# A change to a kernel

A Trainium2 kernel in raw Bass. Each change is traced through the code before it is run; then its result is given, and at the end why.

## The inputs

From the reference program:

~~~python
kernel_name = 'mk_xattn_ffn_d1_seqx_r4_d5b3d6'
~~~

The reference program's inputs, by name, type and shape:

~~~text
x: float32 [4, 512, 256]
ctx_1024: float32 [4, 512, 256]
L0_xattn_wq: float32 [256, 256]
L0_xattn_wk: float32 [256, 256]
L0_xattn_wv: float32 [256, 256]
L0_xattn_wo: float32 [256, 256]
L0_ffn_w1: float32 [4, 256, 1024]
L0_ffn_b1: float32 [4, 1024]
L0_ffn_w2: float32 [4, 1024, 256]
L0_ffn_b2: float32 [4, 256]
L0_ffn_wr: float32 [256, 4]
L0_ffn_br: float32 [4]
~~~

## The kernel

This version passes the check below. Parts that the changes do not touch are left out, as marked.

~~~python
import concourse.bass as bass
from concourse import mybir
from contextlib import ExitStack
F32 = mybir.dt.float32
F32R = mybir.dt.float32r
I32 = mybir.dt.int32
U32 = mybir.dt.uint32
ACT = mybir.ActivationFunctionType
ALU = mybir.AluOpType
X = mybir.AxisListType.X
P = 128
B, L, D = 4, 512, 256
NI = L // P
DC = D // P
# ... lines 15 to 17 left out
H, E = 1024, 4
HC = H // P
EPS = 1e-5
N = B * L
TS = 256
NS = TS // P
NT = (2 * N + E * (TS - 1)) // TS
# ... lines 25 to 27 left out
ROW = D + 1 + E
NOBODY = 2 * N
COLS = {}
# ... lines 31 to 34 left out
    COLS[_name] = (_at, _at + _n)
    _at += _n
NCONST = _at
def xattn_ffn_kernel(nc, x, ctx_in, wq, wk, wv, wo, w1, b1, w2, b2, wr, br, consts, out):
    with ExitStack() as stack:
        at = [16512]
        def place(name, shape, dt=F32):
            n = 4
            for s in shape[1:]:
                n *= s
            t = nc.alloc_sbuf_tensor_at(name, shape, dt, offset=at[0])
            at[0] += (n + 31) // 32 * 32
            return t
        def sem(name):
            return stack.enter_context(nc.semaphore(name))
        rows = nc.dram_tensor("rows_by_expert", (ROWS, ROW), F32)
        out_rows = out.rearrange("b t d -> (b t) d")
        ct = place("constants", [P, NCONST])
        def const(name, rows_=P):
            a, z = COLS[name]
            return ct[0:rows_, a:z]
        w1raw = place("w1raw", [P, E, DC, H])
        w2hi = place("w2hi", [P, E, HC, D], F32R)
        w2lo = place("w2lo", [P, E, HC, D], F32R)
        b1t = place("b1t", [P, E, HC])
        table = place("tile_table", [1, 2, NT], I32)
        fillrow = place("fill_row", [1, E], I32)
        sofar = place("chosen_so_far", [P, B * NI + 1, E])
        gam = place("gelu_b1", [P, E * HC])
        gamhi = place("gelu_b1_hi", [P, E * HC], F32R)
        gamlo = place("gelu_b1_lo", [P, E * HC], F32R)
# ... lines 66 to 72 left out
        prods = place("products", [P, 2, 4, D])
        fx = place("folded_x", [P, NI, D])
        fc = place("folded_ctx", [P, NI, D])
        fct = place("folding_ctx", [P, 2, D])
        cs = place("ctx_ring", [P, 2, NI, D])
        cross = place("cross_spectrum", [P, 2, 2, D])
        cwo = place("ctx_wo", [P, DC, 2, D])
        vwo = place("value_wo", [P, DC, 2, D])
        mixt = place("mix_t", [P, DC, P])
        evens = place("even_part", [P, DC, TS])
        corr = place("corr", [P, DC, L])
        xt2 = nc.alloc_sbuf_tensor_at("xhat_t", [P, DC, L], F32, offset=at[0] - DC * L * 4)
        wv_s = place("wv_s", [P, DC, D])
        wo_s = place("wo_s", [P, DC, D])
# ... lines 87 to 93 stand in the diff
        vare = place("var_eps", [P, NI, 1])
        nmr = place("neg_mean_rstd", [P, NI, 1])
        stats2 = place("stats2", [P, NI, 6])
        mv2 = place("mean_var2", [P, NI, 2])
        rstd2 = place("rstd2", [P, NI, 1])
        vare2 = place("var_eps2", [P, NI, 1])
        nmr2 = place("neg_mean_rstd2", [P, NI, 1])
# ... lines 101 to 134 left out
        at[0] = phases
        w1hi = place("w1hi", [P, 2, DC, H], F32R)
        w1lo = place("w1lo", [P, 2, DC, H], F32R)
        start_hs = at[0]
        hs = place("hidden", [P, HC, TS])
        kb = place("row_shift", [P, E, D])
        xhi = place("xhat_hi", [P, 2, DC, TS], F32R)
        xlo = place("xhat_lo", [P, 2, DC, TS], F32R)
# ... lines 143 to 148 stand in the diff
        hlo = place("hidden_lo", [P, 2, HC, TS], F32R)
        yk = place("y_shifted", [P, NS, D])
        yg = place("y_gated", [P, 2, NS, D])
        end_b = at[0]
        at[0] = start_hs
        b2b = place("b2_all", [P, E, D])
        ck = place("gelu_b1_w2", [P, E, D])
        assert at[0] <= start_hhi
# ... lines 157 to 167 stand in the diff
        s_dfull, s_dfree = sem("bank01_full"), sem("bank01_free")
        s_b1x, s_b1t = sem("b1_transposed"), sem("b1_copied")
        s_mv, s_rstd, s_xn, s_fx, s_fc = [sem(n) for n in ("x_stats", "x_rstd", "x_normed", "x_folded", "ctx_folded")]
        s_kq, s_kev, s_prod, s_cross = [sem(n) for n in ("kq_spectra", "k_copied", "kq_products", "cross_ready")]
        s_inv, s_even, s_corr, s_ntop, s_exp6, s_mix = [sem(n) for n in
            ("inverse_ready", "even_copied", "corr_ready", "neg_max_ready", "exp6_ready", "mix_ready")]
        s_cwo, s_cwoc, s_vwo, s_vwoc, s_mt, s_mtc, s_att, s_x1 = [sem(n) for n in
            ("ctx_wo_ready", "ctx_wo_copied", "value_wo_ready", "value_wo_copied", "mix_transposed", "mix_t_copied",
             "att_ready", "x1_ready")]
        s_mv2, s_rstd2, s_xhat, s_log, s_gap, s_exg = [sem(n) for n in
            ("x1_stats", "x1_rstd", "xhat_ready", "logits_ready", "gap_ready", "exp_gap_ready")]
        s_chosen, s_pre, s_rank, s_route, s_table = [sem(n) for n in
            ("chosen_ready", "prefix_ready", "prefix_read", "route_ready", "table_ready")]
        s_scat = [sem(f"scattered{i}") for i in range(2)]
        s_blank, s_fill, s_x1out = sem("blank_ready"), sem("padding_written"), sem("x1_written")
        s_dve, s_pool = sem("vector_step"), sem("gpsimd_step")
        s_gam, s_gamhi, s_gamlo, s_ck, s_kb = [sem(n) for n in
            ("gelu_b1_ready", "gelu_b1_hi_ready", "gelu_b1_lo_ready", "c_ready", "row_shift_ready")]
        s_xg = [sem(f"tile_in{i}") for i in range(2)]
        s_tr, s_xhi, s_xlo, s_w1hi, s_w1lo = [sem(n) for n in
# ... lines 188 to 199 stand in the diff
        KF = HC // 2
        def in_pairs(eng, tile, first, last):
            pairs = (last + 1 - first) // 2
# ... lines 203 to 210 left out
        def _(sp):
            def load_x(b):
                if b >= 2:
                    sp.wait_ge(s_fx, b - 1)
                sp.dma_start(xn[:, b % 2, :, :], x[b].rearrange("(i p) d -> p i d", p=P)).then_inc(s_xin[b % 2], 16)
            def load_residual(b):
                if b >= 2:
                    sp.wait_ge(s_x1out, 16 * (b - 1))
                    sp.wait_ge(s_xhat, b - 1)
                sp.dma_start(xs[:, b % 2, :, :], x[b].rearrange("(p i) d -> p i d", p=P)).then_inc(s_xres[b % 2], 16)
            def load_ctx(b):
                if b >= 2:
# ... lines 223 to 241 stand in the diff
            sp.dma_start(wr_s[:, :, :], wr.rearrange("(c p) n -> p c n", p=P)).then_inc(s_wr, 16)
# ... lines 243 to 250 stand in the diff
                sp.dma_start(rows[a:a + TS, :].rearrange("(s p) c -> p s c", p=P), blank[:, :, :].broadcast_to((P, NS, ROW))).then_inc(s_fill, 16)
            for b in range(B):
                if b + 2 < B:
                    load_x(b + 2)
                    load_ctx(b + 2)
                sp.wait_ge(s_x1, b + 1)
# ... lines 257 to 265 stand in the diff
            for e in range(E):
                r = sp.value_load(fillrow[0:1, e:e + 1], min_val=e * REGION, max_val=e * REGION + N)
                sp.dma_start(rows[bass.ds(r, TS), :].rearrange("(s p) c -> p s c", p=P), blank[:, :, :].broadcast_to((P, NS, ROW))).then_inc(s_fill, 16)
            sp.wait_ge(s_fill, 16 * (SPARE + E))
            for r in range(2):
                sp.wait_ge(s_scat[r], 16 * 2 * NI * (B // 2))
            def load_tile(t, r, turn, first=False):
# ... lines 273 to 279 stand in the diff
            in_pairs(sp, load_tile, 2, NT - 1)
        @block.gpsimd
        def _(pool):
            n = [0]
            def step(ins):
                ins.then_inc(s_pool, 1)
                n[0] += 1
# ... lines 287 to 298 stand in the diff
                    pool.wait_ge(read, b)
                step(nc.gpsimd.tensor_scalar(v[:, :, :], src[:, :, 1:2], EPS, None, ALU.add))
                step(nc.gpsimd.tensor_tensor(r[:, :, :], v[:, :, :], mhalf[:, :, :], ALU.pow))
                step(nc.gpsimd.tensor_tensor(v[:, :, :], src[:, :, 0:1], r[:, :, :], ALU.mult))
                nc.gpsimd.tensor_scalar(m[:, :, :], v[:, :, :], -1.0, None, ALU.mult).then_inc(done, 1)
            def fold_ctx(b):
                pool.wait_ge(s_cin[b % 2], 16 * (b // 2 + 1))
                if b:
                    pool.wait_ge(s_dfull, use_of["front", b - 1, 1] + 1)
                c = cs[:, b % 2, :, :]
                step(nc.gpsimd.tensor_tensor(fct[:, :, :], c[:, 0:2, :], c[:, 2:4, :], ALU.add))
                nc.gpsimd.tensor_tensor(fc[:, 2:4, :], c[:, 0:2, :], c[:, 2:4, :], ALU.subtract)
                nc.gpsimd.tensor_tensor(fc[:, 0, :], fct[:, 0, :], fct[:, 1, :], ALU.add)
                step(nc.gpsimd.tensor_tensor(fc[:, 1, :], fct[:, 0, :], fct[:, 1, :], ALU.subtract))
                nc.gpsimd.memset(mhalf[:, :, :], -0.5).then_inc(s_fc, 1)
            def cross_spectrum(b):
                for eo in range(2):
                    pool.wait_ge(s_prod, 2 * b + eo + 1)
                    if b:
                        pool.wait_ge(s_inv, 2 * b)
                    pr = prods[:, eo, :, :]
                    if eo == 0:
                        step(nc.gpsimd.tensor_scalar(cross[:, 0, 0, :], pr[:, 1, :], const("NOTDC"), None, ALU.mult))
                        nc.gpsimd.tensor_tensor(cross[:, 0, 0, :], cross[:, 0, 0, :], pr[:, 0, :], ALU.add)
                        step(nc.gpsimd.tensor_tensor(cross[:, 0, 1, :], pr[:, 3, :], pr[:, 2, :], ALU.subtract))
                        nc.gpsimd.tensor_copy(cross[0:1, 0, 1, :], prods[0:1, 0, 1, :]).then_inc(s_cross, 1)
                    else:
                        nc.gpsimd.tensor_tensor(cross[:, 1, 0, :], pr[:, 0, :], pr[:, 1, :], ALU.add)
                        nc.gpsimd.tensor_tensor(cross[:, 1, 1, :], pr[:, 3, :], pr[:, 2, :], ALU.subtract).then_inc(s_cross, 1)
            def scatter(b):
                r = b % 2
                pool.wait_ge(s_route, b + 1)
                pool.wait_ge(s_xhat, b + 1)
                for k in range(2):
                    for i in range(NI):
                        pool.indirect_dma_start(
                            out=rows[:, :], out_offset=bass.IndirectOffsetOnAxis(ap=pos[:, b, k, i:i + 1], axis=0),
                            in_=pay[:, r, i, :], in_offset=None, bounds_check=ROWS - 1,
# ... lines 337 to 365 stand in the diff
                pool.wait_ge(s_w1hi, 2 * t + 2)
                if not first:
                    pool.wait_ge(s_h, HC * (t - 1))
                for c in range(DC):
                    nc.gpsimd.tensor_tensor(w1lo[:, r, c, :], w1raw[:, bass.ds(e, 1), c, :].rearrange("p a h -> p (a h)"),
                                            w1hi[:, r, c, :].bitcast(F32), ALU.subtract).then_inc(s_w1lo, 1)
            def add_rows(t, r, first=False):
                pool.wait_ge(s_meta, 2 * t + 2)
                if not first:
                    pool.wait_ge(s_hold, t)
# ... lines 376 to 381 left out
                nc.gpsimd.tensor_tensor(hold[:, 1:2], hold[:, 0:1], hold[:, 0:1], ALU.add).then_inc(s_hold, 1)
# ... lines 383 to 387 left out
            def tile(t, r, turn, edge=None):
                if edge != "last":
                    split_w1(t + 1, 1 - r, edge == "first")
                if edge != "first":
                    add_rows(t - 1, 1 - r, edge == "second")
# ... lines 393 to 399 stand in the diff
            tile(0, 0, 0, "first")
            tile(1, 1, 0, "second")
            in_pairs(pool, tile, 2, NT - 2)
            tile(NT - 1, (NT - 1) % 2, (NT - 1) // 2, "last")
# ... lines 404 to 406 left out
        def _(act):
            nc_act = nc.scalar.activation
            def normed(b, src, dst, r, m, ready, done):
                act.wait_ge(ready, b + 1)
                for i in range(NI):
                    last = nc_act(dst[:, i, 0:D], src[:, i, :], ACT.Identity, bias=m[:, i, :], scale=r[:, i, :])
                last.then_inc(done, 1)
            def norm_x(b):
                normed(b, xn[:, b % 2, :, :], xn[:, b % 2, :, :], rstd, nmr, s_rstd, s_xn)
# ... lines 416 to 438 stand in the diff
                                  accum_out=sum6[:, 0, c, :])
                last.then_inc(s_exp6, 1)
            def values(b):
                for c in range(DC):
                    act.wait_ge(s_cwo, 2 * b + c + 1)
                    if b:
                        act.wait_ge(s_vwo, 2 * b)
                    nc_act(cwo[:, c, :, :], ps[:, INV + c, :], ACT.Copy).then_inc(s_cwoc, 1)
                for c in range(DC):
                    act.wait_ge(s_vwo, 2 * b + c + 1)
# ... lines 449 to 454 stand in the diff
                if b >= 2:
                    act.wait_ge(s_scat[b % 2], 16 * 2 * NI * (b // 2))
                normed(b, xs[:, b % 2, :, :], pay[:, b % 2, :, :], rstd2, nmr2, s_rstd2, s_xhat)
                for k in range(2):
                    from_bank(use_of["xhat", b, k], xt2[:, k, :])
# ... lines 460 to 485 stand in the diff
                    act.wait_ge(s_h, HC * (t - 1))
                    act.wait_ge(s_w1lo, 2 * t - 2)
                for c in range(DC):
                    nc_act(w1hi[:, r, c, :], w1raw[:, bass.ds(e, 1), c, :].rearrange("p a h -> p (a h)"),
                           ACT.Copy).then_inc(s_w1hi, 1)
                nc_act(b1c[:, r, :], b1t[:, bass.ds(e, 1), :].rearrange("p a h -> p (a h)"), ACT.Copy).then_inc(s_b1c, 1)
            def split_x(t, r, first=False):
                act.wait_ge(s_tr, t + 1)
                if not first:
                    act.wait_ge(s_h, HC * (t - 1))
                nc_act(xhi[:, r, :, :], ps[:, XT, :], ACT.Copy).then_inc(s_xhi, 1)
            def gelus(t, r, first=False):
                act.wait_ge(s_b1c, t + 1)
                for h in range(HC):
                    act.wait_ge(s_h, HC * t + 2 * (h // 2) + 2)
                    if not first:
                        act.wait_ge(s_hlo, KF * (t - 1) + h // 2 + 1)
                    nc_act(hs[:, h, :], ps[:, HB + h // 2, (h % 2) * TS:(h % 2 + 1) * TS], ACT.Gelu,
                           bias=b1c[:, r, h:h + 1]).then_inc(s_gelu, 1)
# ... lines 505 to 509 left out
            act.wait_ge(s_x1, B)
# ... lines 511 to 515 left out
            tile(0, 0, 0, "first")
            in_pairs(act, tile, 1, NT - 2)
            tile(NT - 1, (NT - 1) % 2, (NT - 1) // 2, "last")
        @block.vector
        def _(dve):
            v = nc.vector
            n = [0]
            def step(ins):
                ins.then_inc(s_dve, 1)
                n[0] += 1
                dve.wait_ge(s_dve, n[0])
# ... lines 527 to 535 left out
            def stats_x(b):
                dve.wait_ge(s_xin[b % 2], 16 * (b // 2 + 1))
                moments(b, xn[:, b % 2, :, :], stats, mv, s_rstd, s_mv)
            def fold_x(b):
                dve.wait_ge(s_xn, b + 1)
                if b:
                    dve.wait_ge(s_dfull, use_of["front", b - 1, 3] + 1)
                a = xn[:, b % 2, :, :]
                step(v.tensor_tensor(fx[:, 2:4, :], a[:, 0:2, :], a[:, 2:4, :], ALU.subtract))
# ... lines 545 to 550 stand in the diff
                    dve.wait_ge(s_kev, 2 * b + eo + 1)
                    if b:
                        dve.wait_ge(s_cross, 2 * b - 1 + eo)
                    q = ps[:, QEV + 2 * eo, :].rearrange("p (r c) -> p r c", r=2)
                    v.tensor_tensor(prods[:, eo, 0:2, :], q, ks[:, eo, :, :], ALU.mult)
                    v.tensor_tensor(prods[:, eo, 2:4, :], q, ks[:, eo, ::-1, :], ALU.mult).then_inc(s_prod, 1)
            def top_lags(b):
                for c in range(DC):
                    dve.wait_ge(s_even, 2 * b + c + 1)
                    if b:
                        dve.wait_ge(s_log, b)
                    odd = ps[:, INV + c, TS:2 * TS]
                    v.tensor_tensor(corr[:, c, 0:TS], evens[:, c, :], odd, ALU.add)
                    v.tensor_tensor(corr[:, c, TS:L], evens[:, c, :], odd, ALU.subtract).then_inc(s_corr, 1)
                for c in range(DC):
                    dve.wait_ge(s_corr, 2 * b + c + 1)
# ... lines 567 to 591 left out
            def add_att(b):
# ... lines 593 to 595 left out
                v.tensor_tensor(xb, ps[:, ATT:ATT + 2, :].rearrange("p a n -> p (a n)"), xb, ALU.add).then_inc(s_x1, 1)
                dve.wait_ge(s_x1, b + 1)
                moments(b, xs[:, b % 2, :, :], stats2, mv2, s_rstd2, s_mv2)
            def choose(b):
                dve.wait_ge(s_log, b + 1)
# ... lines 601 to 607 left out
                v.tensor_tensor(gap[:, :], best[:, :, 1], best[:, :, 0], ALU.subtract).then_inc(s_gap, 1)
# ... lines 609 to 621 left out
            def route(b):
                r = b % 2
                dve.wait_ge(s_pre, b + 1)
                v.tensor_tensor(rank[:, :, :], ps[:, LOG, 64:64 + NI * E].rearrange("p (i e) -> p i e", e=E),
                                const("REGION").rearrange("p (i e) -> p i e", e=E), ALU.add).then_inc(s_rank, 1)
                dve.wait_ge(s_rank, b + 1)
# ... lines 628 to 639 left out
                step(v.tensor_tensor(gate[:, :], exg[:, :], den[:, 1, :], ALU.mult))
                v.tensor_tensor(gsplit[:, 0, :, :], onehot[:, 0, :, :], den[:, 1, :].unsqueeze(2).broadcast_to((P, NI, E)), ALU.mult)
# ... lines 642 to 648 stand in the diff
                step(v.tensor_copy(scr[:, 0, :], scri[:, 1, :]))
                tiles, ends, jump = scr[:, 0, :], scr[:, 1, :], scr[:, 2, :]
# ... lines 651 to 657 left out
                step(v.tensor_tensor(gd[:, :, :], ge[:, :, :], jump.unsqueeze(2).broadcast_to((1, E, NT)), ALU.mult))
                step(v.tensor_reduce(tbf[:, 1, :], gd[:, :, :].rearrange("p e t -> p t e"), X, ALU.add))
# ... lines 660 to 688 stand in the diff
            step(v.tensor_tensor(ck[:, :, :].rearrange(flat), ps[:, CB:CB + 2, :].rearrange("p a n -> p (a n)"),
                                 b2b[:, :, :].rearrange(flat), ALU.add))
            v.tensor_tensor(kb[:, :, :], b2b[:, :, :], ck[:, :, :], ALU.subtract)
            step(v.tensor_reduce(csum[:, :], ck[:, :, :].rearrange("p e d -> p d e"), X, ALU.add))
            v.tensor_tensor(kb[:, :, :], kb[:, :, :], csum[:, :].unsqueeze(1).broadcast_to((P, E, D)), ALU.add).then_inc(s_kb, 1)
            def split_x(t, r):
                dve.wait_ge(s_xhi, t + 1)
                v.tensor_tensor(xlo[:, r, :, :].rearrange("p c n -> p (c n)"), ps[:, XT, :],
                                xhi[:, r, :, :].rearrange("p c n -> p (c n)").bitcast(F32), ALU.subtract).then_inc(s_xlo, 1)
            def split_h(t, r, early=False):
                if not early:
                    dve.wait_ge(s_f2, 2 * t - 2)
                for q in range(KF):
                    dve.wait_ge(s_gelu, HC * t + 2 * q + 2)
                    v.tensor_copy(hhi[:, r, 2 * q:2 * q + 2, :], hs[:, 2 * q:2 * q + 2, :]).then_inc(s_hhi, 1)
                    dve.wait_ge(s_hhi, KF * t + q + 1)
                    v.tensor_tensor(hlo[:, r, 2 * q:2 * q + 2, :], hs[:, 2 * q:2 * q + 2, :],
                                    hhi[:, r, 2 * q:2 * q + 2, :].bitcast(F32), ALU.subtract).then_inc(s_hlo, 1)
            def shift_y(t, first=False):
                e = dve.value_load(table[0:1, 0, bass.ds(t, 1)], min_val=0, max_val=E - 1)
                for s in range(NS):
                    dve.wait_ge(s_f2, 2 * t + s + 1)
                    if not first:
# ... lines 712 to 732 stand in the diff
            in_pairs(dve, tile, 2, NT - 2)
            tile(NT - 1, (NT - 1) % 2, (NT - 1) // 2, "last")
            shift_y(NT - 1)
        @block.tensor
        def _(pe):
            mm = nc.tensor.matmul
# ... lines 739 to 743 left out
            def front(b):
                for src, f, ready in ((0, fc, s_fc), (1, fx, s_fx)):
                    pe.wait_ge(ready, b + 1)
                    for c in range(DC):
                        bank = take_bank(use_of["front", b, 2 * src + c])
                        w = slice(c * P, (c + 1) * P)
                        quarters = bank[:, 0:2 * P].rearrange("p (r h n) -> p r h n", r=2, h=2)
                        mm(quarters[:, :, 0, :], f[:, 0, w], const("F_AA"), start=True, stop=True)
                        mm(quarters[:, :, 1, :], f[:, 1, w], const("F_AB"), start=True, stop=True)
                        for k in range(2):
                            last = mm(bank[:, 2 * P:4 * P], f[:, 2 + k, w],
                                      const("F_B")[:, k * D:(k + 1) * D], start=(k == 0), stop=(k == 1))
                        last.then_inc(s_dfull, 1)
            def project(b):
                pe.wait_ge(s_dfree, use_of["front", b, 3] + 1)
                for eo in range(2):
                    for src, w in ((0, wk_s), (1, wq_s)):
                        bk = KEV + 2 * eo + src
                        if b:
                            if src == 1:
                                pe.wait_ge(s_prod, 2 * b - 1 + eo)
                            elif eo == 1:
# ... lines 766 to 775 stand in the diff
                                          spec[:, src, c, (2 * eo + ri) * P:(2 * eo + ri + 1) * P], w[:, c, :],
                                          start=(c == 0), stop=(c == DC - 1))
                        last.then_inc(s_kq, 1)
            def inverse(b):
# ... lines 780 to 785 stand in the diff
                        dst = ps[:, INV + c, eo * TS:(eo + 1) * TS]
                        mm(dst, cross[:, eo, 0, w], const(g0), start=True, stop=False)
                        last = mm(dst, cross[:, eo, 1, w], const(g1), start=False, stop=True)
# ... lines 789 to 796 stand in the diff
                                      cs[:, b % 2, 2 * half + k, c * P:(c + 1) * P], wo_s[:, k, :],
                                      start=(k == 0), stop=(k == 1))
                    last.then_inc(s_cwo, 1)
                for c in range(DC):
                    for d in range(DC):
                        pe.wait_ge(s_cwoc, 2 * b + d + 1)
                        last = mm(ps[:, ATT + c, :], wv_s[:, d, c * P:(c + 1) * P],
                                  cwo[:, d, :, :].rearrange("p a n -> p (a n)"), start=(d == 0), stop=(d == DC - 1))
                    last.then_inc(s_vwo, 1)
# ... lines 806 to 816 left out
            def logits(b):
                pe.wait_ge(s_xhat, b + 1)
                for c in range(DC):
                    bank = take_bank(use_of["xhat", b, c])
                    for i in range(NI):
# ... lines 822 to 828 stand in the diff
                                  start=(c == 0), stop=(c == DC - 1))
                last.then_inc(s_log, 1)
            def prefix(b):
                pe.wait_ge(s_chosen, b + 1)
                dst = ps[:, LOG, 64:64 + NI * E]
                mm(dst, const("TRI"), chosen[:, :, :].rearrange("p i e -> p (i e)"), start=True, stop=False)
# ... lines 835 to 863 stand in the diff
                dst = ps[:, CB + e // 2, (e % 2) * D:(e % 2 + 1) * D]
                for h in range(HC):
                    j = e * HC + h
                    for k, (g, w) in enumerate(((gamhi, w2hi), (gamhi, w2lo), (gamlo, w2hi))):
                        last = mm(dst, g[:, j:j + 1].broadcast_to((P, P)), w[:, e, h, :],
                                  start=(h == 0 and k == 0), stop=(h == HC - 1 and k == 2))
            last.then_inc(s_ck, 1)
            def transpose_tile(t, r, turn, first=False):
                pe.wait_ge(s_xg[r], 16 * (turn + 1))
# ... lines 873 to 879 left out
            def up(t, r, first=False):
                pe.wait_ge(s_xlo, t + 1)
                pe.wait_ge(s_w1lo, 2 * t + 2)
                for h in range(HC):
                    if not first:
                        pe.wait_ge(s_gelu, HC * (t - 1) + 2 * (h // 2) + 2)
# ... lines 886 to 915 left out
            pe.wait_ge(s_x1, B)
            tile(0, 0, 0, "first")
            pe.wait_ge(s_kb, 1)
            tile(1, 1, 0, "second")
            in_pairs(pe, tile, 2, NT - 2)
            tile(NT - 1, (NT - 1) % 2, (NT - 1) // 2, "last")
# ... lines 922 to 977 left out
~~~

## The check

Each version is built for the chip and then run in the instruction-level simulator with its race detector on. The run must end, and the outputs must be finite and agree with the reference within bounds. A version can fail by a data race, a semaphore race, a deadlock, NaN or inf, wrong values, a read of memory that it has not written, or a refusal by the build. The simulator fills memory that was never written with NaN and refuses most reads of bytes that still belong to an earlier tile.

## Change 1, to the kernel above

~~~diff
--- before.py
+++ after.py
@@ -87,7 +87,7 @@
         wr_s = place("wr_s", [P, DC, E])
         br_s = place("br_s", [P, E])
         b1rows = place("b1rows", [E * HC, P])
-        w2stage = place("w2_stage", [P, 2, D])
+        w2stage = place("w2_stage", [P, 2, 2, D])
         stats = place("stats", [P, NI, 6])
         mv = place("mean_var", [P, NI, 2])
         rstd = place("rstd", [P, NI, 1])
@@ -143,6 +143,7 @@
         b1c = place("b1_tile", [P, 2, HC])
         idt = place("tokens_tile", [P, 2, NS, 1], I32)
         gt = place("gates_tile", [P, 2, NS, 1])
+        meta = place("rows_meta", [P, 2, NS, ROW - D])
         xg = place("rows_in", [P, 2, NS, ROW])
         start_hhi = at[0]
         hhi = place("hidden_hi", [P, 2, HC, TS], F32R)
@@ -157,11 +158,12 @@
         assert max(end_a, end_b) <= nc.sbuf_usable_end
         ps = stack.enter_context(nc.psum_tensor("banks", [P, 8, L], F32))
         SPEC, KEV, QEV, KOD, INV = 0, 2, 3, 4, 6
-        ATT, LOG, CNT = 4, 2, 2
+        ATT, LOG = 4, 7
         XT, HB, YB, CB = 0, 1, 5, 6
         s_cst, s_wqk, s_wvo, s_wr, s_b1, s_b2, s_w1 = [sem(n) for n in
-            ("const_in", "wq_wk_in", "wv_wo_in", "wr_br_in", "b1_in", "b2_in", "w1_in")]
-        s_w2in, s_w2 = sem("w2_stage_in"), sem("w2_split")
+            ("rest_of_constants_in", "wq_wk_in", "wv_wo_in", "wr_br_in", "b1_in", "b2_in", "w1_in")]
+        s_fwd = sem("forward_transform_in")
+        s_w2in, s_w2hi, s_w2 = sem("w2_stage_in"), sem("w2_hi_ready"), sem("w2_split")
         s_xin = [sem(f"x_in{i}") for i in range(2)]
         s_xres = [sem(f"residual_in{i}") for i in range(2)]
         s_cin = [sem(f"ctx_in{i}") for i in range(2)]
@@ -188,12 +190,12 @@
             ("tile_transposed", "xhat_hi_ready", "xhat_lo_ready", "w1_hi_ready", "w1_lo_ready")]
         s_b1c, s_h, s_gelu, s_hhi, s_hlo, s_f2 = [sem(n) for n in
             ("b1_tile_ready", "hidden_sums", "gelu_ready", "hidden_hi_ready", "hidden_lo_ready", "expert_out")]
-        s_hold = sem("wait_step_done")
+        s_hold, s_taken = sem("wait_step_done"), sem("meta_taken")
         s_yk, s_yg, s_meta, s_add = [sem(n) for n in ("y_shifted_ready", "y_gated_ready", "meta_ready", "added")]
-        uses = [("front", 0, k) for k in range(4)]
+        uses = [("front", b, k) for b in range(2) for k in range(4)]
         for b in range(B):
-            if b + 1 < B:
-                uses += [("front", b + 1, k) for k in range(4)]
+            if b + 2 < B:
+                uses += [("front", b + 2, k) for k in range(4)]
             uses += [("xhat", b, k) for k in range(2)]
         use_of = {u: n for n, u in enumerate(uses)}
         NUSE = len(uses)
@@ -223,19 +225,15 @@
                     sp.wait_ge(s_fc, b - 1)
                     sp.wait_ge(s_cwo, 2 * (b - 1))
                 sp.dma_start(cs[:, b % 2, :, :], ctx_in[b].rearrange("(i p) d -> p i d", p=P)).then_inc(s_cin[b % 2], 16)
-            def load_w2(k):
-                if k:
-                    sp.wait_ge(s_w2, k)
-                e, h = k // 4, 2 * (k % 4)
-                sp.dma_start(w2stage[:, :, :],
-                             w2[e, h * P:(h + 2) * P, :].rearrange("(h p) d -> p h d", p=P)).then_inc(s_w2in, 16)
+            fwd = COLS["G_RE"][0]
             load_x(0)
-            sp.dma_start(ct[:, :], consts).then_inc(s_cst, 16)
             load_ctx(0)
+            sp.dma_start(ct[:, 0:fwd], consts[:, 0:fwd]).then_inc(s_fwd, 16)
             sp.dma_start(wk_s[:, :, :], wk.rearrange("(c p) n -> p c n", p=P)).then_inc(s_wqk, 16)
             sp.dma_start(wq_s[:, :, :], wq.rearrange("(c p) n -> p c n", p=P)).then_inc(s_wqk, 16)
             load_x(1)
             load_ctx(1)
+            sp.dma_start(ct[:, fwd:NCONST], consts[:, fwd:NCONST]).then_inc(s_cst, 16)
             sp.dma_start(wv_s[:, :, :], wv.rearrange("(c p) n -> p c n", p=P)).then_inc(s_wvo, 16)
             sp.dma_start(wo_s[:, :, :], wo.rearrange("(c p) n -> p c n", p=P)).then_inc(s_wvo, 16)
             sp.dma_start(b1rows[:, :], b1.rearrange("e (h p) -> (e h) p", p=P)).then_inc(s_b1, 16)
@@ -243,8 +241,6 @@
             sp.dma_start(br_s[:, :], br.partition_broadcast(P)).then_inc(s_wr, 16)
             load_residual(0)
             load_residual(1)
-            for k in range(4):
-                load_w2(k)
             sp.wait_ge(s_blank, 2)
             for k in range(SPARE):
                 a = E * REGION + k * TS
@@ -257,9 +253,6 @@
                 sp.dma_start(out[b].rearrange("(p i) d -> p i d", p=P), xs[:, b % 2, :, :]).then_inc(s_x1out, 16)
                 if b + 2 < B:
                     load_residual(b + 2)
-                if b < 3:
-                    for k in range(4 * b + 4, 4 * b + 8):
-                        load_w2(k)
             sp.wait_ge(s_x1, B)
             sp.dma_start(b2b[:, :, :], b2.partition_broadcast(P)).then_inc(s_b2, 16)
             sp.wait_ge(s_table, 1)
@@ -273,7 +266,7 @@
                 a = sp.value_load(table[0:1, 1, bass.ds(t, 1)], min_val=0, max_val=ROWS - TS)
                 if not first:
                     sp.wait_ge(s_tr, t - 1)
-                    sp.wait_ge(s_meta, 2 * t - 2)
+                    sp.wait_ge(s_taken, t - 1)
                 sp.dma_start(xg[:, r, :, :], rows[bass.ds(a, TS), :].rearrange("(s p) c -> p s c", p=P)).then_inc(s_xg[r], 16)
             load_tile(0, 0, 0, True)
             load_tile(1, 1, 0, True)
@@ -287,12 +280,6 @@
                 pool.wait_ge(s_pool, n[0])
             def load_w1(e):
                 pool.dma_start(w1raw[:, e, :, :], w1[e].rearrange("(c p) h -> p c h", p=P)).then_inc(s_w1, 16)
-            def split_w2(k):
-                pool.wait_ge(s_w2in, 16 * (k + 1))
-                e, h = k // 4, 2 * (k % 4)
-                step(nc.gpsimd.tensor_copy(w2hi[:, e, h:h + 2, :], w2stage[:, :, :]))
-                nc.gpsimd.tensor_tensor(w2lo[:, e, h:h + 2, :], w2stage[:, :, :], w2hi[:, e, h:h + 2, :].bitcast(F32),
-                                        ALU.subtract).then_inc(s_w2, 1)
             def rsqrt(b, src, v, r, m, ready, done, read):
                 pool.wait_ge(ready, b + 1)
                 if b:
@@ -337,29 +324,30 @@
                             oob_is_err=True).then_inc(s_scat[r], 16)
             step(nc.gpsimd.memset(mhalf[:, :, :], -0.5))
             step(nc.gpsimd.memset(hold[:, :], 0.0))
-            load_w1(0)
             fold_ctx(0)
             rsqrt(0, mv, vare, rstd, nmr, s_mv, s_rstd, s_xn)
+            load_w1(0)
+            fold_ctx(1)
+            rsqrt(1, mv, vare, rstd, nmr, s_mv, s_rstd, s_xn)
+            load_w1(1)
             step(nc.gpsimd.memset(blank[:, :, :], 0.0))
             nc.gpsimd.memset(blank[:, :, D:D + 1].bitcast(I32), NOBODY).then_inc(s_blank, 1)
             nc.gpsimd.memset(sofar[:, 0, :], 0.0).then_inc(s_blank, 1)
-            fold_ctx(1)
-            rsqrt(1, mv, vare, rstd, nmr, s_mv, s_rstd, s_xn)
-            load_w1(1)
+            pool.wait_ge(s_cst, 16)
             cross_spectrum(0)
             for b in range(B):
-                if b < 2:
+                if b + 1 < B:
+                    cross_spectrum(b + 1)
+                if b + 2 < B:
                     load_w1(b + 2)
-                for k in range(4 * b, 4 * b + 4):
-                    split_w2(k)
-                    if k % 4 == 1:
-                        rsqrt(b, mv2, vare2, rstd2, nmr2, s_mv2, s_rstd2, s_xhat)
-                        if b + 1 < B:
-                            cross_spectrum(b + 1)
-                if b + 2 < B:
                     rsqrt(b + 2, mv, vare, rstd, nmr, s_mv, s_rstd, s_xn)
                     fold_ctx(b + 2)
-                scatter(b)
+                if b == B - 1:
+                    scatter(b - 1)
+                rsqrt(b, mv2, vare2, rstd2, nmr2, s_mv2, s_rstd2, s_xhat)
+                if 0 < b < B - 1:
+                    scatter(b - 1)
+            scatter(B - 1)
             last_token = pool.to_reg(N - 1)
             def split_w1(t, r, first=False):
                 e = pool.value_load(table[0:1, 0, bass.ds(t, 1)], min_val=0, max_val=E - 1)
@@ -393,7 +381,6 @@
             pool.wait_ge(s_x1, B)
             pool.wait_ge(s_table, 1)
             pool.wait_ge(s_w1, 16 * E)
-            split_w1(0, 0, True)
             for q in range(2):
                 pool.wait_ge(s_scat[q], 16 * 2 * NI * (B // 2))
             pool.wait_ge(s_x1out, 16 * B)
@@ -416,23 +403,36 @@
             def from_bank(use, dst):
                 act.wait_ge(s_dfull, use + 1)
                 nc_act(dst, ps[:, SPEC + use % 2, :], ACT.Copy).then_inc(s_dfree, 1)
-            def front(b):
+            def front(b, src):
                 if b:
                     act.wait_ge(s_kq, 4 * b)
-                for k in range(4):
+                for k in (2 * src, 2 * src + 1):
                     from_bank(use_of["front", b, k], spec[:, k // 2, k % 2, :])
+            def load_w2(k):
+                e, h = k // 4, 2 * (k % 4)
+                act.dma_start(w2stage[:, k % 2, :, :],
+                              w2[e, h * P:(h + 2) * P, :].rearrange("(h p) d -> p h d", p=P)).then_inc(s_w2in, 16)
+            def split_w2(k):
+                if k + 1 < 4 * E:
+                    if k:
+                        act.wait_ge(s_w2, k)
+                    load_w2(k + 1)
+                act.wait_ge(s_w2in, 16 * (k + 1))
+                e, h = k // 4, 2 * (k % 4)
+                nc_act(w2hi[:, e, h:h + 2, :], w2stage[:, k % 2, :, :], ACT.Copy).then_inc(s_w2hi, 1)
             def copy_k(b):
                 for eo in range(2):
                     act.wait_ge(s_kq, 4 * b + 2 * eo + 1)
                     if b:
                         act.wait_ge(s_prod, 2 * b - 1 + eo)
                     nc_act(ks[:, eo, :, :], ps[:, KEV + 2 * eo, :], ACT.Copy).then_inc(s_kev, 1)
-            def evens_exp(b):
+            def evens_copy(b):
                 for c in range(DC):
                     act.wait_ge(s_inv, 2 * b + c + 1)
                     if b:
                         act.wait_ge(s_corr, 2 * b - 1 + c)
                     nc_act(evens[:, c, :], ps[:, INV + c, 0:TS], ACT.Copy).then_inc(s_even, 1)
+            def exp_top(b):
                 act.wait_ge(s_ntop, b + 1)
                 for c in range(DC):
                     last = nc_act(ex6[:, c, 0:KTOP], top[:, c, 0:KTOP], ACT.Exp, bias=ntop[:, c, :],
@@ -449,6 +449,7 @@
                     if b:
                         act.wait_ge(s_att, b)
                     nc_act(vwo[:, c, :, :], ps[:, ATT + c, :], ACT.Copy).then_inc(s_vwoc, 1)
+            def copy_mix(b):
                 act.wait_ge(s_mt, b + 1)
                 nc_act(mixt[:, :, :], ps[:, INV, 0:D], ACT.Copy).then_inc(s_mtc, 1)
             def norm_x1(b):
@@ -460,26 +461,49 @@
             def exp_gap(b):
                 act.wait_ge(s_gap, b + 1)
                 nc_act(exg[:, :], gap[:, :], ACT.Exp).then_inc(s_exg, 1)
+            load_w2(0)
             norm_x(0)
+            front(0, 0)
+            front(0, 1)
+            norm_x(1)
+            copy_k(0)
+            front(1, 0)
+            front(1, 1)
             act.wait_ge(s_b1x, 1)
             nc_act(b1t[:, :, :], ps[:, INV + 1, 0:E * HC], ACT.Copy).then_inc(s_b1t, 1)
-            front(0)
-            norm_x(1)
-            copy_k(0)
-            for b in range(B):
-                evens_exp(b)
-                if b + 1 < B:
-                    front(b + 1)
-                values(b)
-                if b + 1 < B:
-                    copy_k(b + 1)
-                norm_x1(b)
-                if b + 2 < B:
-                    norm_x(b + 2)
-                exp_gap(b)
+            act.wait_ge(s_b1t, 1)
             nc_act(gam[:, :], b1t[:, :, :], ACT.Gelu).then_inc(s_gam, 1)
             act.wait_ge(s_gam, 1)
             nc_act(gamhi[:, :], gam[:, :], ACT.Copy).then_inc(s_gamhi, 1)
+            split_w2(0)
+            evens_copy(0)
+            exp_top(0)
+            k = 1
+            for b in range(B):
+                if b + 1 < B:
+                    copy_k(b + 1)
+                    split_w2(k)
+                    k += 1
+                values(b)
+                if b + 2 < B:
+                    norm_x(b + 2)
+                copy_mix(b)
+                if b + 1 < B:
+                    evens_copy(b + 1)
+                if b + 2 < B:
+                    front(b + 2, 0)
+                if b + 1 < B:
+                    exp_top(b + 1)
+                    split_w2(k)
+                    k += 1
+                if b + 2 < B:
+                    front(b + 2, 1)
+                norm_x1(b)
+                for _ in range(3 if b < B - 1 else 0):
+                    split_w2(k)
+                    k += 1
+                exp_gap(b)
+            assert k == 4 * E
             def split_w1(t, r, first=False):
                 e = act.value_load(table[0:1, 0, bass.ds(t, 1)], min_val=0, max_val=E - 1)
                 if not first:
@@ -545,6 +569,11 @@
                 step(v.tensor_tensor(a[:, 0:2, :], a[:, 0:2, :], a[:, 2:4, :], ALU.add))
                 v.tensor_tensor(fx[:, 0, :], a[:, 0, :], a[:, 1, :], ALU.add)
                 v.tensor_tensor(fx[:, 1, :], a[:, 0, :], a[:, 1, :], ALU.subtract).then_inc(s_fx, 1)
+            def split_w2(k):
+                dve.wait_ge(s_w2hi, k + 1)
+                e, h = k // 4, 2 * (k % 4)
+                v.tensor_tensor(w2lo[:, e, h:h + 2, :], w2stage[:, k % 2, :, :], w2hi[:, e, h:h + 2, :].bitcast(F32),
+                                ALU.subtract).then_inc(s_w2, 1)
             def products(b):
                 for eo in range(2):
                     dve.wait_ge(s_kq, 4 * b + 2 * eo + 2)
@@ -642,7 +671,7 @@
                 step(v.tensor_tensor(gsplit[:, 1, :, :], onehot[:, 1, :, :], gate[:, :].unsqueeze(2).broadcast_to((P, NI, E)), ALU.mult))
                 v.tensor_tensor(pay[:, r, :, D + 1:ROW], gsplit[:, 0, :, :], gsplit[:, 1, :, :], ALU.add).then_inc(s_route, 1)
             def tile_table():
-                cnt = ps[0:1, CNT, 96:96 + E]
+                cnt = ps[0:1, LOG, 96:96 + E]
                 v.tensor_scalar(scri[:, 0, :], cnt, float(TS - 1), None, ALU.add)
                 step(v.tensor_tensor(fillrow[:, :], cnt, const("REGION", 1)[:, 0:E], ALU.add))
                 step(v.tensor_scalar(scri[:, 1, :], scri[:, 0, :], 8, None, ALU.arith_shift_right))
@@ -660,29 +689,43 @@
                 step(v.scalar_tensor_tensor(tbf[:, 2, :], const("TILE", 1), float(TS), tbf[:, 1, :], ALU.mult, ALU.add))
                 v.tensor_copy(table[:, 0, :], tbf[:, 0, :])
                 v.tensor_copy(table[:, 1, :], tbf[:, 2, :]).then_inc(s_table, 1)
-            dve.wait_ge(s_cst, 16)
             v.memset(lg[:, :, :], -3.0e38)
             stats_x(0)
             fold_x(0)
             stats_x(1)
+            products(0)
             fold_x(1)
-            products(0)
             dve.wait_ge(s_blank, 2)
             dve.wait_ge(s_wr, 32)
+            dve.wait_ge(s_cst, 16)
+            top_lags(0)
+            dve.wait_ge(s_gamhi, 1)
+            v.tensor_tensor(gamlo[:, :], gam[:, :], gamhi[:, :].bitcast(F32), ALU.subtract).then_inc(s_gamlo, 1)
+            split_w2(0)
+            k = 1
             for b in range(B):
-                top_lags(b)
+                if b + 1 < B:
+                    products(b + 1)
+                if b:
+                    route(b - 1)
+                if b + 2 < B:
+                    stats_x(b + 2)
+                if b + 1 < B:
+                    split_w2(k)
+                    k += 1
+                if b + 2 < B:
+                    fold_x(b + 2)
                 add_att(b)
                 if b + 1 < B:
-                    products(b + 1)
-                if b + 2 < B:
-                    stats_x(b + 2)
+                    top_lags(b + 1)
+                    split_w2(k)
+                    k += 1
                 choose(b)
-                if b + 2 < B:
-                    fold_x(b + 2)
-                route(b)
+                for _ in range(3 if b < B - 1 else 0):
+                    split_w2(k)
+                    k += 1
+            route(B - 1)
             tile_table()
-            dve.wait_ge(s_gamhi, 1)
-            v.tensor_tensor(gamlo[:, :], gam[:, :], gamhi[:, :].bitcast(F32), ALU.subtract).then_inc(s_gamlo, 1)
             dve.wait_ge(s_ck, 1)
             dve.wait_ge(s_b2, 16)
             flat = "p e d -> p (e d)"
@@ -712,21 +755,33 @@
                         dve.wait_ge(s_yg, 2 * t - 1 + s)
                     v.tensor_tensor(yk[:, s, :], ps[:, YB + s, 0:D], kb[:, bass.ds(e, 1), :].rearrange("p a d -> p (a d)"),
                                     ALU.add).then_inc(s_yk, 1)
-            def take_meta(t, r, turn, first=False):
-                e = dve.value_load(table[0:1, 0, bass.ds(t, 1)], min_val=0, max_val=E - 1)
+            def take_in(t, r, turn, first=False):
                 dve.wait_ge(s_xg[r], 16 * (turn + 1))
                 if not first:
+                    dve.wait_ge(s_meta, 2 * t - 2)
+                v.tensor_copy(meta[:, r, :, :], xg[:, r, :, D:ROW]).then_inc(s_taken, 1)
+            def pass_meta(t, r, first=False):
+                e = dve.value_load(table[0:1, 0, bass.ds(t, 1)], min_val=0, max_val=E - 1)
+                dve.wait_ge(s_taken, t + 1)
+                if not first:
                     dve.wait_ge(s_add, 32 * (t - 1))
-                v.tensor_copy(idt[:, r, :, :], xg[:, r, :, D:D + 1].bitcast(I32)).then_inc(s_meta, 1)
-                v.tensor_copy(gt[:, r, :, :], xg[:, r, :, bass.ds(e + (D + 1), 1)]).then_inc(s_meta, 1)
+                v.tensor_copy(idt[:, r, :, :], meta[:, r, :, 0:1].bitcast(I32)).then_inc(s_meta, 1)
+                v.tensor_copy(gt[:, r, :, :], meta[:, r, :, bass.ds(e + 1, 1)]).then_inc(s_meta, 1)
             def tile(t, r, turn, edge=None):
                 if edge != "last":
+                    take_in(t + 1, 1 - r, turn + r, edge == "first")
                     split_x(t + 1, 1 - r)
                 split_h(t, r, edge in ("first", "second"))
                 if edge != "first":
                     shift_y(t - 1, edge == "second")
-                take_meta(t, r, turn, edge in ("first", "second"))
+                pass_meta(t, r, edge in ("first", "second"))
+            e = dve.value_load(table[0:1, 0, 0:1], min_val=0, max_val=E - 1)
+            for c in range(DC):
+                dve.wait_ge(s_w1hi, c + 1)
+                v.tensor_tensor(w1lo[:, 0, c, :], w1raw[:, bass.ds(e, 1), c, :].rearrange("p a h -> p (a h)"),
+                                w1hi[:, 0, c, :].bitcast(F32), ALU.subtract).then_inc(s_w1lo, 1)
             dve.wait_ge(s_kb, 1)
+            take_in(0, 0, 0, True)
             split_x(0, 0)
             tile(0, 0, 0, "first")
             tile(1, 1, 0, "second")
@@ -766,10 +821,8 @@
                                 pe.wait_ge(s_kev, 2 * b)
                             else:
                                 pe.wait_ge(s_kev, 2 * b - 1)
-                            if eo == 1:
-                                pe.wait_ge(s_x1, b)
-                            elif src == 0 and b >= 2:
-                                pe.wait_ge(s_rank, b - 1)
+                            if eo == 1 and b >= 2:
+                                pe.wait_ge(s_x1, b - 1)
                         for ri in range(2):
                             for c in range(DC):
                                 last = mm(ps[:, bk, ri * D:(ri + 1) * D],
@@ -780,6 +833,8 @@
                 pe.wait_ge(s_cross, 2 * b + 2)
                 if b:
                     pe.wait_ge(s_mtc, b)
+                if b >= 2:
+                    pe.wait_ge(s_rank, b - 1)
                 for c in range(DC):
                     w = slice(c * P, (c + 1) * P)
                     for eo, (g0, g1) in enumerate((("G_RE", "G_IE"), ("G_RO", "G_IO"))):
@@ -789,8 +844,11 @@
                     last.then_inc(s_inv, 1)
             def values(b):
                 pe.wait_ge(s_corr, 2 * b + 2)
-                pe.wait_ge(s_prod, 2 * b + 2)
-                for c in range(DC):
+                if b + 1 < B:
+                    pe.wait_ge(s_prod, 2 * b + 4)
+                for c in range(DC):
+                    if c == 1 and b:
+                        pe.wait_ge(s_rank, b)
                     for half in range(2):
                         for k in range(2):
                             last = mm(ps[:, INV + c, half * D:(half + 1) * D],
@@ -822,7 +880,7 @@
                         last = nc.tensor.transpose(bank[:, i * P:(i + 1) * P], pay[:, b % 2, i, c * P:(c + 1) * P], ident)
                     last.then_inc(s_dfull, 1)
                 pe.wait_ge(s_dfree, use_of["xhat", b, 1] + 1)
-                pe.wait_ge(s_kev, 2 * min(b + 1, B - 1) + 1)
+                pe.wait_ge(s_corr, 2 * min(b + 2, B))
                 for i in range(NI):
                     for c in range(DC):
                         last = mm(ps[:, LOG, i * E:(i + 1) * E], xt2[:, c, i * P:(i + 1) * P], wr_s[:, c, :],
@@ -835,29 +893,33 @@
                 last = mm(dst, const("ONES"), sofar[:, NI * b:NI * (b + 1), :].rearrange("p i e -> p (i e)"),
                           start=False, stop=True)
                 if b == B - 1:
-                    last = mm(ps[:, CNT, 96:96 + E], const("ONES"), sofar[:, B * NI, :], start=True, stop=True)
+                    last = mm(ps[:, LOG, 96:96 + E], const("ONES"), sofar[:, B * NI, :], start=True, stop=True)
                 last.then_inc(s_pre, 1)
+            pe.wait_ge(s_fwd, 16)
+            front(0)
+            pe.wait_ge(s_wqk, 32)
+            project(0)
+            front(1)
             pe.wait_ge(s_cst, 16)
             pe.wait_ge(s_b1, 16)
             nc.tensor.transpose(ps[:, INV + 1, 0:E * HC], b1rows[:, :], const("IDENT", E * HC)[:, 0:E * HC]).then_inc(s_b1x, 1)
-            front(0)
-            pe.wait_ge(s_wqk, 32)
-            project(0)
             pe.wait_ge(s_b1t, 1)
+            inverse(0)
             pe.wait_ge(s_wvo, 32)
             pe.wait_ge(s_wr, 32)
-            inverse(0)
             for b in range(B):
                 if b + 1 < B:
-                    front(b + 1)
+                    project(b + 1)
+                if b:
+                    prefix(b - 1)
                 values(b)
                 attend(b)
                 if b + 1 < B:
-                    project(b + 1)
+                    inverse(b + 1)
+                if b + 2 < B:
+                    front(b + 2)
                 logits(b)
-                if b + 1 < B:
-                    inverse(b + 1)
-                prefix(b)
+            prefix(B - 1)
             pe.wait_ge(s_w2, 4 * E)
             pe.wait_ge(s_gamlo, 1)
             for e in range(E):
~~~

### Trace

1. The diff, in order.
- `w2stage` grows from `[P, 2, D]` to `[P, 2, 2, D]`; a `meta` tile `[P, 2, NS, 5]` is added.
- `LOG` and the count move to PSUM bank 7; `CNT` goes. New semaphores: `s_fwd`, `s_w2hi`, `s_taken`.
- `uses` puts two fronts ahead.
- SP: constants are loaded in two parts; the `load_w2` calls leave SP; `load_tile` waits on `s_taken`.
- Pool: `split_w2` and `split_w1(0, 0, True)` leave; cross spectra, rsqrt and scatters are reordered.
- ACT: takes `load_w2` and the `w2hi` half of the split, with `s_w2in` and `s_w2hi`; its loop is reordered.
- DVE: takes the `w2lo` half (`s_w2`), `take_in`/`pass_meta`, and the first `w1lo` split (`s_w1lo`).
- PE: waits and order change around banks 2 to 7; `prefix` is delayed by one batch.

2. Space and operands. `w2stage` grows by 2 KiB per partition (2*2*256*4 = 4096 bytes against 2048), and `meta` adds 2*2*5*4 = 80 bytes. Growth is small and the total cannot be formed from the printed lines. `nc_act(w2hi..., w2stage[:, k % 2], ACT.Copy)` is an SBUF-to-SBUF ACTIVATE over 512 elements, and the DVE subtraction reads two SBUF inputs on all 128 partitions. Both are legal placements.

3. Split counts. ACT runs `split_w2(0)`, then `k` = 1 to 5 for b=0, 6 to 10 for b=1, 11 to 15 for b=2, and none for b=3. That ends at 16 = `4 * E`, as the assert asks. DVE counts 0, then 1+1+3 for each of three batches, also 16. PE's `s_w2 >= 16` can be reached.

4. Slots of `w2stage`. Does `load_w2(k + 1)` overwrite a slot in use? It writes slot (k+1)%2, last held by k-1. The line before it is `act.wait_ge(s_w2, k)`, which DVE raises after it has read slot k-1, itself after `s_w2hi >= k`. For k=1 the load of 2 goes to slot 0 after `s_w2 >= 1`; for k=14 the load of 15 goes to slot 1 after `s_w2 >= 14`. Reuse is closed.

5. Arrival in `w2stage`. Does `act.wait_ge(s_w2in, 16 * (k + 1))` prove that load k landed? Run it by hand. ACT issues `load_w2(0)` before `norm_x(0)`, incrementing `s_w2in` by 16. `split_w2(0)` has `k + 1 < 16`, and `if k:` is false, so `load_w2(1)` is issued with no wait on `s_w2in` at all. Only then comes `s_w2in >= 16`. Both DMAs may be outstanding, and both increment `s_w2in`.

6. First trip continued. Could intervening work order load 0 before load 1? Between them ACT waits on `s_rstd`, `s_dfull`, `s_kq`, `s_b1x`, `s_b1t` and `s_gam`; none comes from load 0. Elapsed time is likely long, but no semaphore records the landing. A middle trip, k=5: `s_w2 >= 5` proves loads 0 to 4 landed, a floor of 80. Load 6 is issued, then `s_w2in >= 96` is awaited with loads 5 and 6 both open. Sixteen increments from any mixture of the two meet it. For k=14, loads 14 and 15 are open at the wait for 240. Only k=15, where no further load is issued, waits for the full count 256.

7. Does one ACT queue order the two loads? The Trainium skill's DMA page says that completion is not FIFO per issuing engine, and that two in-flight DMAs sharing a semaphore let such a wait pass before the earlier one has landed; it asks for one semaphore per in-flight slot. The old SP code had `sp.wait_ge(s_w2, k)` before load k, so one load at most was open. Several neighbours with two slots use a pair: `s_xin`, `s_xres`, `s_cin`, `s_xg`, `s_scat`. `s_w2in` remains a single `sem("w2_stage_in")`. Suspicion confirmed: the wait can be met by different increments, and the ACT read of slot k%2 is then unordered with load k's write.

8. `s_w1lo` now has two incrementers. DVE adds 2 for tile 0, and Pool's `split_w1(1, ...)` adds 2 after `s_w1hi >= 4`. PE's `up(0)` first waits `s_xlo >= 1`, which DVE raises in `split_x(0, 0)` after its two `w1lo` instructions, and VectorE's queue is FIFO. ACT's `split_w1(2)` waits `s_h >= 8`, behind `up(0)`. The data is therefore ordered through `s_xlo`; yet no printed line shows whether Pool's and DVE's increments are themselves ordered, perhaps a second, weaker point of the same kind.

9. Bank 7. `inverse(b + 1)` fills banks 6 and 7; `logits(b)` writes bank 7 only after `s_corr >= 2 * min(b + 2, B)`, so DVE has read both halves, and the even copy came before that. `prefix(b - 1)` then uses columns 64 on, and `values(b)` for `c == 1` waits `s_rank >= b` before overwriting. At b=1 that is `s_rank >= 1`, raised by `route(0)`, which DVE runs at the top of batch 1. This closes.

10. Deadlock. ACT in batch b runs three `split_w2` before `exp_gap(b)`; DVE runs three after `choose(b)`. `choose` raises `s_gap`; the printed uses of `exg` stand in `route`, which DVE runs a batch later, though lines 609 to 621 are left out. `products(b + 1)` needs `copy_k(b + 1)`, first in ACT's batch. No cycle appears in the printed lines.

11. `meta`. `take_in(0)` writes it after `s_xg[0] >= 16`; `pass_meta(0)` reads after `s_taken >= 1`. `take_in(t)` waits `s_meta >= 2t - 2`, so slot r is free; `load_tile(t)` waits `s_taken >= t - 1`, and `s_tr` as well. Closed.

12. Weighing. The `s_w2in` hazard exists on every schedule for k = 0 to 14, because nothing in the program orders load k's completion against load k+1's increments; it is met at `split_w2(0)`, early in the run. The resulting data may well be right in a timed simulation, but the race detector looks at the ordering. The forecast is a semaphore race, on the wait `s_w2in >= 16` after two outstanding loads.

Verdict before the run: it fails with a semaphore race (chance of passing: 8 in 100).

### Result

The version failed with a semaphore race.

~~~text
SemaphoreRace: Activation (I-880) waits for semaphore $108 w2_stage_in >= 16, which can be met by Activation (I-839) (incremented it to 16) and also by Activation (I-878) (incremented it to 32): on hardware the wait may pass after either.
~~~

## Trying a fix

Steps 5 to 7 found it: I-839 is `load_w2(0)` (to 16), I-878 `load_w2(1)` (to 32), and I-880 waits for 16. Each slot gets its own semaphore. For step 8's `s_w1lo` a Pool wait behind VectorE is added as a precaution. Two further faults, a wait cycle and bank 7 reuse, are mended too.

~~~diff
--- before.py
+++ after.py
@@ -164,5 +164,6 @@
             ("rest_of_constants_in", "wq_wk_in", "wv_wo_in", "wr_br_in", "b1_in", "b2_in", "w1_in")]
         s_fwd = sem("forward_transform_in")
-        s_w2in, s_w2hi, s_w2 = sem("w2_stage_in"), sem("w2_hi_ready"), sem("w2_split")
+        s_w2in = [sem(f"w2_stage_in{i}") for i in range(2)]
+        s_w2hi, s_w2 = sem("w2_hi_ready"), sem("w2_split")
         s_xin = [sem(f"x_in{i}") for i in range(2)]
         s_xres = [sem(f"residual_in{i}") for i in range(2)]
@@ -385,4 +386,5 @@
                 pool.wait_ge(s_scat[q], 16 * 2 * NI * (B // 2))
             pool.wait_ge(s_x1out, 16 * B)
+            pool.wait_ge(s_w1lo, DC)
             tile(0, 0, 0, "first")
             tile(1, 1, 0, "second")
@@ -412,5 +414,5 @@
                 e, h = k // 4, 2 * (k % 4)
                 act.dma_start(w2stage[:, k % 2, :, :],
-                              w2[e, h * P:(h + 2) * P, :].rearrange("(h p) d -> p h d", p=P)).then_inc(s_w2in, 16)
+                              w2[e, h * P:(h + 2) * P, :].rearrange("(h p) d -> p h d", p=P)).then_inc(s_w2in[k % 2], 16)
             def split_w2(k):
                 if k + 1 < 4 * E:
@@ -418,5 +420,5 @@
                         act.wait_ge(s_w2, k)
                     load_w2(k + 1)
-                act.wait_ge(s_w2in, 16 * (k + 1))
+                act.wait_ge(s_w2in[k % 2], 16 * (k // 2 + 1))
                 e, h = k // 4, 2 * (k % 4)
                 nc_act(w2hi[:, e, h:h + 2, :], w2stage[:, k % 2, :, :], ACT.Copy).then_inc(s_w2hi, 1)
@@ -499,4 +501,6 @@
                 if b + 2 < B:
                     front(b + 2, 1)
+                if b + 1 < B:
+                    act.wait_ge(s_w2, k)
                 norm_x1(b)
                 for _ in range(3 if b < B - 1 else 0):
@@ -587,6 +591,6 @@
                 for c in range(DC):
                     dve.wait_ge(s_even, 2 * b + c + 1)
-                    if b:
-                        dve.wait_ge(s_log, b)
+                    if b >= 2:
+                        dve.wait_ge(s_log, b - 1)
                     odd = ps[:, INV + c, TS:2 * TS]
                     v.tensor_tensor(corr[:, c, 0:TS], evens[:, c, :], odd, ALU.add)
@@ -923,4 +927,5 @@
             pe.wait_ge(s_w2, 4 * E)
             pe.wait_ge(s_gamlo, 1)
+            pe.wait_ge(s_table, 1)
             for e in range(E):
                 dst = ps[:, CB + e // 2, (e % 2) * D:(e % 2 + 1) * D]
~~~

Each slot's next load follows the wait for its last. `top_lags(1)` awaited `s_log >= 1` while `logits(0)` awaited `s_corr >= 4`: a deadlock. The wait becomes `b - 1`; as `xt2` aliases `corr`, ScalarE now awaits the `s_w2` step behind `top_lags(b + 1)`. TensorE awaits `s_table` before the `CB` sums overwrite the ranks and counts in bank 7. One semaphore is added and no space. Left-out waits in `top_lags` and `choose` could still close a cycle, so passing is likely, not certain. Chance of passing: 72 in 100.

The patched version failed with a data race.

~~~text
RaceCondition: Single-core race (core 0)
WRITE(b1_tile_133) without proper synchronization with prior op READ(b1_tile_133) which is Activation instruction #148, but this WRITE is only synchronized with Activation instructions through #144.
Prior Instruction I-1193 : ACT Activation wait:S[hidden_sums]>=2 out=[dt.float32@hidden_129_set:[[2048, 128], [1, 256]]] in=[dt.float32@banks_set+512:[[4096, 128], [1, 256]], dt.float32@b1_tile_133_set:[[16, 128], [1, 1]], 1, 0] func=ActivationFunctionType.Gelu  update:S[gelu_ready]++1
Current Instruction I-1265 : ACT Activation out=[dt.float32@b1_tile_133_set:[[16, 128], [1, 8]]] in=[dt.float32@b1t_53_set:R[Activation_tmp_1263][[32, 128], [1, 8]], 0, 1, 0] func=ActivationFunctionType.Copy  update:S[b1_tile_ready]++1
~~~

### A second try, on top of the first

The semaphore race is gone and the run goes past the early phases; a race that it hid now shows. I-1193 (#148) is the first GELU of tile 0, reading `b1c` slot 0. I-1265 is the `b1c` copy of tile 2 in ScalarE's `split_w1`. Its printed waits, `s_h >= 8` and `s_w1lo >= 2`, say nothing of GELUs. Formerly `load_tile(2)` waited for `s_meta >= 2`, raised after `split_h(0)` had awaited `s_gelu >= 8`; likely the order reached ScalarE through `s_tr`. Change 1 put `s_taken >= 1` there, raised before any GELU, so the message finds synchronization only through #144, likely `split_x(1)`. A repair must order slot reuse behind its last GELU. A direct `s_gelu` wait does so and keeps the earlier load.

~~~diff
--- before.py
+++ after.py
@@ -514,4 +514,5 @@
                     act.wait_ge(s_h, HC * (t - 1))
                     act.wait_ge(s_w1lo, 2 * t - 2)
+                    act.wait_ge(s_gelu, HC * (t - 1))
                 for c in range(DC):
                     nc_act(w1hi[:, r, c, :], w1raw[:, bass.ds(e, 1), c, :].rearrange("p a h -> p (a h)"),
~~~

For tile t the count `HC * (t - 1)` covers every GELU through tile t - 2, the last reader of the slot. ScalarE issues those earlier itself, so no cycle arises, and no space or semaphore is added. Among the other printed slots in the tile loop, `meta` has its own wait on `s_meta`, `xg` on `s_tr` and `s_taken`, `w1hi` on `s_h` and `s_w1lo`. Left-out lines may have leaned on the old `s_meta` order too, which is the remaining risk. Chance of passing: 77 in 100.

The patched version passed the check.

The pass confirms the patch set as a whole, and both reported races are gone; it was not run on a chip. The patch cures them. It orders a little more than needed: `s_table` also holds the sums for e = 0, 1, which go to bank 6, and `s_gelu` also holds the `w1hi` copies. The hunks for `s_w1lo`, `s_log`, `s_w2` and `s_table` were never tested alone, and the path through `s_tr` rests on left-out lines.

## Why change 1 failed

A count proves a load only if no other open load can supply it. The Trainium skill's DMA page asks for one semaphore per in-flight slot and reports stale reads on trn2 otherwise, so a chip can be harmed too (not run). Before the change SP waited `s_w2` for k before load k, so one load at most was open.

The second fault has another rule: a wait that is weakened for one buffer may have ordered others. The old `s_meta` wait likely also kept reuse of `b1c` behind its GELUs; part of that path is in left-out lines. Reader and writer there are both ScalarE, whose queue is strict FIFO, so harm on a chip is not shown.

The trace in hindsight. Steps 5 to 7 decided the first result. In step 6, "`s_w2 >= 5` proves loads 0 to 4 landed" is false: it rests on the wait `s_w2in >= 80`, made with load 5 already issued, so it proves the count of 80 and not which loads landed; for the same reason step 4's "Reuse is closed" holds for the readers of the slot only. In step 10, "No cycle appears in the printed lines" is false. `logits(0)` waits `s_corr` for 2 * min(2, 4) = 4, while `top_lags(1)`, which raises `s_corr` to 4, first waits `s_log >= 1`, raised by `logits(0)`. That deadlock was never reported, the semaphore race coming first; the patched version waits `s_log` for b - 1 and only from b = 2. Step 9's "This closes" is false: `CB` = 6 lets e = 2, 3 write bank 7 with no printed wait for `route(3)` or the count read there (not reported); the patched version waits for `s_table`. That step's "DVE has read both halves" is also inexact: `top_lags` reads only the odd half from PSUM, and ScalarE copies the even half to `evens`. Step 8's second point, on `s_w1lo`, was not reported either; the patched version adds a Pool wait there, whose need is not shown. Step 11's "Closed" holds for `meta` and `xg`, but the step did not ask what else the replaced `s_meta` wait had ordered: the second result's race on `b1c` likely came from there.

To carry over. When a load is moved ahead of the wait for the previous one, check that each in-flight slot has its own semaphore. When a wait is added, as on `s_corr` here, follow its producer back to its own waits before calling the order free of cycles. When a wait is replaced by an earlier one, as `s_meta` by `s_taken` here, look for every buffer that the old one kept in order.
